# A change to a kernel

A Trainium2 kernel in raw Bass for eight cores. Each change is traced through the code before it is run; then its result is given, and at the end why.

## The inputs

From the reference program:

~~~python
kernel_name = 'mk_seq_preln_d1_jaxref_1024_b08b44'
~~~

The reference program's inputs, by name, type and shape, before any split over the cores:

~~~text
L0_attn_x: float32 [8, 2048, 1024]
L0_attn_Wq: float32 [1024, 1024]
L0_attn_Wk: float32 [1024, 1024]
L0_attn_Wv: float32 [1024, 1024]
L0_attn_Wo: float32 [1024, 1024]
L0_ffn_g1: float32 [1024]
L0_ffn_Wq: float32 [1024, 1024]
L0_ffn_Wdkv: float32 [1024, 512]
L0_ffn_Wuk: float32 [512, 1024]
L0_ffn_Wuv: float32 [512, 1024]
L0_ffn_Wo: float32 [1024, 1024]
L0_ffn_g2: float32 [1024]
L0_ffn_gate_w: float32 [1024, 8]
L0_ffn_w1: float32 [8, 1024, 2048]
L0_ffn_w2: float32 [8, 2048, 1024]
~~~

## The kernel

This version passes the check below. Parts that the changes do not touch are left out, as marked.

~~~python
import numpy as np
from contextlib import ExitStack
import concourse.bass as bass
import concourse.mybir as mybir
from concourse.bass import broadcast_tensor_aps
from concourse.bass_utils import run_bass_kernel_spmd
F32 = mybir.dt.float32
BF16 = mybir.dt.bfloat16
AF = mybir.ActivationFunctionType
ALU = mybir.AluOpType
AX = mybir.AxisListType
I32 = mybir.dt.int32
U32 = mybir.dt.uint32
Row = bass.IndirectOffsetOnAxis
S, D, H, DH, LAT, NE, ED = 2048, 1024, 16, 64, 512, 8, 2048
NT = S // 128
KD = D // 128
KL = LAT // 128
KH = ED // 128
NB, NA = 39, 20
BLOCK = [i // 2 if i % 2 == 0 else NB - 1 - i // 2 for i in range(NB)]
ORDER = [0, 7, 1, 6, 2, 5, 3, 4]
SKIP = 1 << 20
EPS_LN, EPS_PF, EPS_RMS = 1e-5, 1e-6, 1e-6
SEMS = (
    "dX0", "dX1", "dX2", "dX3", "dX4", "dX5", "dX6", "dX7", "dX8", "dX9", "dX10", "dX11", "dX12", "dX13", "dX14", "dX15",
    "dWk", "dWv", "dWq", "dG1", "dG2", "dGw", "dWdkv", "dWo", "dWq2", "dWuk", "dWuv", "dWo2", "dPad",
    "dCast0", "dCast7", "dCastA", "dCastB", "dYs", "dYr0", "dYr1", "dYr2", "dYr3", "dOut0", "dOut1", "dZ0", "dZ1", "dZg0", "dZg1", "dZg2", "dZg3",
    "dFirst0", "dFirst1", "dFirst2", "dFirst3", "dW1A0", "dW1A1", "dW1B0", "dW1B1", "dW2A0", "dW2A1", "dW2B0", "dW2B1", "dY",
    "v_cst", "v_pad", "v_bn", "v_st", "v_norm", "v_tr", "v_kf", "v_bd0", "v_kvb", "v_qb", "v_qf", "v_rc", "v_r", "v_qs", "v_res",
    "v_pj", "v_on", "v_orc", "v_or", "v_ti", "v_ln2", "v_y", "v_z", "v_logit", "v_rt", "v_oh", "v_gd", "v_pos", "v_bld", "v_sel", "v_meta", "v_tab",
    "v_ev", "v_ysc", "v_qp", "v_sg",
    "a_r", "a_kexp", "a_v", "a_qexp", "a_den", "a_norm", "a_pj", "a_exp", "a_ss", "a_row", "a_z", "a_gx", "a_silu",
    "g_idn", "g_ep", "g_rstd", "g_sel", "g_lc", "g_ln2", "g_ws", "g_vone", "g_mask", "g_sel2", "g_ini", "g_rc", "g_zc", "g_zr", "g_res", "g_nb",
    "t_tr", "t_k", "t_v", "t_kvacc", "t_qg", "t_den", "t_rb", "t_wo", "t_pj", "t_sc", "t_av", "t_wo2",
    "t_ti", "t_logit", "t_rank", "t_cnt", "t_xt", "t_hid", "t_ye",
)
def build():
    nc = bass.Bass("TRN2", target_bir_lowering=False)
    xin = nc.dram_tensor("x", [S, D], F32, kind="ExternalInput").ap()
    out = nc.dram_tensor("out", [S + 128, D], F32, kind="ExternalOutput").ap()
    yd = nc.dram_tensor("yd", [S, D], F32).ap()
    zd = nc.dram_tensor("zd", [S + 128, D], BF16).ap()
    wb1 = nc.dram_tensor("wb1", [NE * 128, KD * ED], BF16).ap()
    wb2 = nc.dram_tensor("wb2", [NE * 128, KH * D], BF16).ap()
# ... lines 46 to 52 left out
    ]:
        wd[name] = nc.dram_tensor(name, shape, F32, kind="ExternalInput").ap()
    accT = nc.alloc_sbuf_tensor("accT", [128, NT * 1024], F32).ap()
    N1 = nc.alloc_sbuf_tensor("N1", [128, 16384], BF16).ap()
    N2 = nc.alloc_sbuf_tensor("N2", [128, 16384], BF16).ap()
    N3 = nc.alloc_sbuf_tensor("N3", [128, 16384], BF16).ap()
    A4 = nc.alloc_sbuf_tensor("A4", [128, 8192], BF16).ap()
    WSb = nc.alloc_sbuf_tensor("WSb", [128, 4096], BF16).ap()
    stg = nc.alloc_sbuf_tensor("stg", [128, 4096], BF16).ap()
    PTb = nc.alloc_sbuf_tensor("PTb", [128, 2048], BF16).ap()
    scrF = nc.alloc_sbuf_tensor("scrF", [128, 1024], F32).ap()
    g2b = nc.alloc_sbuf_tensor("g2b", [128, 1024], BF16).ap()
    g1k = nc.alloc_sbuf_tensor("g1k", [128, 8], F32).ap()
    gwb = nc.alloc_sbuf_tensor("gwb", [128, 64], BF16).ap()
    idn = nc.alloc_sbuf_tensor("idn", [128, 128], BF16).ap()
    cOnes = nc.alloc_sbuf_tensor("cOnes", [128, 128], BF16).ap()
    neg = nc.alloc_sbuf_tensor("neg", [128, 128], BF16).ap()
    cIni = nc.alloc_sbuf_tensor("cIni", [128, 1], F32).ap()
    gts = nc.alloc_sbuf_tensor("gts", [128, 128], F32).ap()
    cst = nc.alloc_sbuf_tensor("cst", [128, 8], F32).ap()
    mv1 = nc.alloc_sbuf_tensor("mv1", [128, 32], F32).ap()
    mv2 = nc.alloc_sbuf_tensor("mv2", [128, 32], F32).ap()
    rs1 = nc.alloc_sbuf_tensor("rs1", [128, 16], F32).ap()
    rs2 = nc.alloc_sbuf_tensor("rs2", [128, 32], F32).ap()
    nb2 = nc.alloc_sbuf_tensor("nb2", [128, 16], F32).ap()
    nb1 = nc.alloc_sbuf_tensor("nb1", [128, 4], F32).ap()
    slotT = nc.alloc_sbuf_tensor("slotT", [128, 640], BF16).ap()
    bst = nc.alloc_sbuf_tensor("bst", [128, 24], F32).ap()
    sm1 = nc.alloc_sbuf_tensor("sm1", [128, 16], F32).ap()
    CONSTS = [EPS_LN, EPS_RMS, 0.0, 1.0, -1.0, -0.5, -0.5, EPS_PF]
# ... lines 83 to 85 left out
    PSQ = nc.alloc_psum_tensor("PSQ", [128, 2048], F32).ap()
    PO0 = nc.alloc_psum_tensor("PO0", [128, 1024], F32).ap()
    PO1 = nc.alloc_psum_tensor("PO1", [128, 1024], F32).ap()
    QB = [PSQ[:, i * 512:(i + 1) * 512] for i in range(4)]
    PO = [PO0, PO1]
    PS4, PS5, PS7 = PO0[:, 0:512], PO0[:, 512:1024], PO1[:, 512:1024]
    PST, PS7b = PO1[:, 0:512].bitcast(BF16), PO1[:, 512:1024].bitcast(BF16)
    SB = [PS4, PS5]
    XB = [PST, PS7b]
    DB = [PS4, PS5, PS7]
# ... lines 96 to 116 left out
    OT = stg.rearrange("p (j n) -> p j n", n=512)
    NP = 4
    PT = [N3[:, 8192 + i * 1024:8192 + (i + 1) * 1024] for i in range(NP)]
    QP = [PTb[:, 0:1024], PTb[:, 1024:2048]]
    OF = N3[:, 0:8192].bitcast(F32).rearrange("p (j n) -> p j n", n=512)
    zb = [WSb[:, 0:1024], WSb[:, 1024:2048]]
    ZT = WSb[:, 2048:3072]
    selA = WSb[:, 3072:4096]
    rt_used = [0]
    def rt_alloc(words, dtype):
        at = 12288 + rt_used[0]
        rt_used[0] += words if dtype is BF16 else 2 * words
        assert rt_used[0] <= 4096
        return N3[:, at:at + words] if dtype is BF16 else N3[:, at:at + 2 * words].bitcast(dtype)
# ... lines 131 to 144 left out
    sel = rt_alloc(40, BF16)
    metaI, gate = rt_alloc(40, I32), rt_alloc(40, F32)
    oD, oH, oL = rt_alloc(512, F32), rt_alloc(512, BF16), rt_alloc(512, BF16)
    SC = [scrF] + [N3[:, 8192 + i * 2048:8192 + (i + 1) * 2048].bitcast(F32) for i in range(2)] + [PTb.bitcast(F32)]
    SG = [N3[:, i * 2048:(i + 1) * 2048].bitcast(F32) for i in range(4)]
    ZB = zb + [selA, stg[:, 0:1024]]
    W1R = [accB[:, 0:16384], N1]
    W2R = [accB[:, 16384:32768], N2]
    zg = [stg[:, i * 1024:(i + 1) * 1024] for i in range(4)]
    xT = [WSb[:, 0:1024], WSb[:, 1024:2048]]
    hidT = [N3[:, 0:2048], N3[:, 2048:4096]]
    ysc = [N3[:, 4096:6144].bitcast(F32), N3[:, 6144:8192].bitcast(F32)]
    padrow = N2[:, 0:2048]
    def acc(t):
        return accT[:, t * 1024:(t + 1) * 1024]
    def acch(t, half):
        return accT[:, t * 1024 + half * 512:t * 1024 + (half + 1) * 512]
    TR_A, TR_B, TR_Z = 0, NT, 2 * NT
    QSEQ = [("q", tg, m) for tg in range(2) for m in range(8)] + [("m", j, h) for j in range(8) for h in range(2)] \
        + [("q", tg, m) for tg in range(2, 4) for m in range(8)]
    PJ = [("c", m, tg) for tg in range(4) for m in range(4)] + [("q", m, tg) for m in range(8) for tg in range(4)] \
        + [("k", m, tg) for m in range(8) for tg in range(4)] + [("v", t, h) for t in range(NT) for h in range(2)]
    def steps_before(g, p):
        return sum(8 * (4 * i + 4) for i in range(g)) + p * (4 * g + 4)
    NSTEP = steps_before(4, 0)
    STEPS = [(g, p, kc) for g in range(4) for p in range(8) for kc in range(4 * g + 4)]
    PLAN = {}
    for _g in (1, 2):
        for _p in range(8):
            _w = [(_g - 1, "fin", j) for j in ([0, 1] if _p == 0 else range(2, 8) if _p == 1 else [])]
            if 4 <= _p:
                _w += [(_g - 1, "zt", _p - 4), (_g - 1, "lg", _p - 4)]
            if 2 <= _p <= 5:
                _w += [(_g - 1, "y", 2 * _p - 4), (_g - 1, "y", 2 * _p - 3)]
            if _g == 2 and _p == 0:
                _w = [(0, "rank", 0)] + _w
            if _g == 2 and _p in (2, 3):
                _w.append((0, "tb", _p - 2))
            _each = -(-len(_w) // (4 * _g + 1))
            for _i, _it in enumerate(_w):
                PLAN.setdefault((_g, _p, 3 + _i // _each), []).append(_it)
    for (_p, _kc), _k, _x in [
        ((0, 3), "rank", 0), ((0, 4), "fin", 0), ((0, 5), "fin", 1), ((0, 6), "fin", 2), ((0, 7), "fin", 3),
        ((0, 8), "fin", 4), ((0, 9), "fin", 5), ((0, 10), "fin", 6), ((0, 11), "fin", 7),
        ((1, 4), "y", 0), ((1, 5), "y", 1), ((1, 9), "tb", 0), ((1, 10), "tb", 1),
        ((2, 4), "y", 2), ((2, 5), "y", 3), ((2, 9), "zt", 0), ((2, 10), "lg", 0), ((2, 11), "y", 4), ((2, 12), "y", 5),
        ((3, 4), "zt", 1), ((3, 5), "lg", 1), ((3, 6), "y", 6), ((3, 7), "y", 7), ((3, 13), "zt", 2), ((3, 14), "lg", 2),
        ((4, 9), "zt", 3), ((4, 10), "lg", 3), ((5, 9), "rank", 0), ((6, 9), "tb", 0), ((6, 10), "tb", 1),
    ]:
        _old = 1 if (_k in ("rank", "tb") and _p < 4) else 2
        PLAN.setdefault((3, _p, _kc), []).append((_old, _k, _x))
    SQUARES = {(1, 12): 8, (2, 8): 9, (3, 3): 10, (3, 11): 11}
    def window(g, p):
        return [it for kc in range(4 * g + 4) for it in PLAN.get((g, p, kc), [])]
    LAST = [(3, "fin", j) for j in range(8)] + [(3, "y", x) for x in range(6)] \
        + [(3, "zt", 0), (3, "lg", 0), (3, "y", 6), (3, "y", 7)] + [(3, k, x) for x in range(1, 4) for k in ("zt", "lg")] \
        + [(3, "rank", 0), (3, "tb", 0), (3, "tb", 1)]
    TI = [it for _g in range(1, 4) for _p in range(8) for it in window(_g, _p)] + LAST
    TIDX = {it: i for i, it in enumerate(TI)}
    stack = ExitStack()
    sm = {n: stack.enter_context(nc.semaphore(n)) for n in SEMS}
    def slot_rows(kq):
        at = kq // 4 * 512
        even, odd = N2q[:, kq % 4 * 2, at:at + 512], N2q[:, kq % 4 * 2 + 1, at:at + 512]
        return even, odd[:, 128:256], odd[:, 0:128]
    def tensor_program(pe):
        def transpose_tile(n, src16):
            if n > 0:
                pe.wait_ge(sm["v_tr"], n)
            for c in range(8):
                ins = pe.matmul(out=PST[:, c * 128:(c + 1) * 128], lhsT=src16[:, c * 128:(c + 1) * 128],
                                rhs=idn, is_transpose=True, start=(c == 0), stop=(c == 7))
            ins.then_inc(sm["t_tr"], 1)
        def kv_tile(t):
            pe.wait_ge(sm["v_kf"], t + 1)
            pe.wait_ge(sm["a_v"], t + 1)
            for j in range(8):
                pe.matmul(out=PO0[:, j * 128:(j + 1) * 128], lhsT=vslot[t % 2][:, j * 128:(j + 1) * 128],
                          rhs=kslot[t % 2][:, j * 128:(j + 1) * 128],
                          start=(t == 0 and j % 4 == 0), stop=(t == NT - 1 and j % 4 == 3))
            for j in range(8):
                ins = pe.matmul(out=PS7[:, j:j + 1], lhsT=kslot[t % 2][:, j * 128:(j + 1) * 128],
                                rhs=cOnes[:, 0:1], start=(t == 0 and j == 0), stop=(t == NT - 1 and j == 7))
            ins.then_inc(sm["t_kvacc"], 1)
# ... lines 229 to 258 left out
        def den_group(tg):
            if tg == 0:
                pe.wait_ge(sm["v_kvb"], 4)
            else:
                pe.wait_ge(sm["a_den"], tg)
            pe.wait_ge(sm["v_qf"], 8 * tg + 8)
            for j in range(8):
                ins = pe.matmul(out=PS7, lhsT=K1B[:, j, :], rhs=N2q[:, j, tg * 512:(tg + 1) * 512],
                                start=(j == 0), stop=(j == 7))
            ins.then_inc(sm["t_den"], 1)
        def scale_pair(tg, j):
            n = 8 * tg + j
            pe.wait_ge(sm["v_r"], tg + 1)
            pe.wait_ge(sm["g_sel"], 2)
            if n >= 2:
                pe.wait_ge(sm["v_qs"], n - 1)
            pe.matmul(out=SB[n % 2], lhsT=selQ[:, j * 128:(j + 1) * 128], rhs=dnH, start=True, stop=False)
            pe.matmul(out=SB[n % 2], lhsT=selQ[:, j * 128:(j + 1) * 128], rhs=dnL, start=False,
                      stop=True).then_inc(sm["t_rb"], 1)
# ... lines 278 to 373 left out
        def weighted(n):
# ... lines 375 to 378 left out
            if kc == 0 and pi >= 2:
                pe.wait_ge(sm["v_on"], pi - 1)
            if kc == 0 and n > 0 and window(*STEPS[n - 1][:2]):
                pe.wait_ge(sm["v_ti"], TIDX[window(*STEPS[n - 1][:2])[-1]] + 1)
            for o in range(2):
                ins = pe.matmul(out=PO[pi % 2][:, o * 512 + off:(o + 1) * 512],
# ... lines 385 to 388 left out
        def tail_item(it, bank, alone):
            tg, kind, x = it
            i = TIDX[it]
            pe.wait_ge(sm["v_ti"], i - (3 if alone else 1)) if i > (3 if alone else 1) else None
            if kind == "fin":
                pe.wait_ge(sm["v_or"], tg + 1)
                pe.matmul(out=bank, lhsT=selA[:, x * 128:(x + 1) * 128], rhs=oH, start=True, stop=False)
                ins = pe.matmul(out=bank, lhsT=selA[:, x * 128:(x + 1) * 128], rhs=oL, start=False, stop=True)
            elif kind == "y":
                pe.wait_ge(sm["v_ti"], TIDX[(tg, "fin", 7)] + 1)
                for j in range(8):
                    ins = pe.matmul(out=bank, lhsT=OT[:, j, (x // 2) * 128:(x // 2 + 1) * 128],
                                    rhs=Wo2[:, j, (x % 2) * 512:(x % 2 + 1) * 512], start=(j == 0), stop=(j == 7))
            elif kind == "zt":
                qt = 4 * tg + x
                if tg < 3:
                    pe.wait_ge(sm["v_z"], qt + 1)
                else:
                    pe.wait_ge(sm["a_z"], x + 1)
                rows = zb[qt % 2] if tg < 3 else ZB[x]
                for c in range(8):
                    ins = pe.matmul(out=bank.bitcast(BF16)[:, c * 128:(c + 1) * 128],
                                    lhsT=rows[:, c * 128:(c + 1) * 128], rhs=idn, is_transpose=True,
                                    start=(c == 0), stop=(c == 7))
            elif kind == "lg":
                pe.wait_ge(sm["v_ti"], TIDX[(tg, "zt", x)] + 1)
                for k in range(KD):
                    ins = pe.matmul(out=bank[:, 0:8], lhsT=ZT[:, k * 128:(k + 1) * 128],
                                    rhs=gwb[:, k * 8:(k + 1) * 8], start=(k == 0), stop=(k == KD - 1))
            elif kind == "rank":
                pe.wait_ge(sm["v_oh"], tg + 1)
                pe.matmul(out=bank[:, 0:32], lhsT=cU, rhs=ohs, start=True, stop=False)
                ins = pe.matmul(out=bank[:, 0:32], lhsT=cOnes, rhs=ohx, start=False, stop=True)
            else:
                pe.wait_ge(sm["v_bld"], 2 * tg + 2)
                n = 512 if x == 0 else 128
                for kq in range(8):
                    ins = pe.matmul(out=bank[:, 0:n], lhsT=slot_rows(kq)[1], rhs=slot_rows(kq)[0 if x == 0 else 2],
                                    start=(kq == 0), stop=(kq == 7))
            ins.then_inc(sm["t_ti"], 1)
        pe.wait_ge(sm["a_pj"], 56)
        pe.wait_ge(sm["v_pj"], 56)
        pe.wait_ge(sm["g_vone"], 2)
        pe.wait_ge(sm["g_mask"], 2)
# ... lines 433 to 437 left out
        for n, (g, p, kc) in enumerate(STEPS):
# ... lines 439 to 442 left out
            if kc == 3 and window(g, p):
                pe.wait_ge(sm["v_on"], 8 * g + p)
            for it in PLAN.get((g, p, kc), []):
                tail_item(it, PO[(p + 1) % 2][:, (TIDX[it] % 2) * 512:(TIDX[it] % 2) * 512 + 512], False)
        pe.wait_ge(sm["a_exp"], NSTEP)
        pe.wait_ge(sm["v_ti"], TIDX[(2, "tb", 1)] + 1)
        for it in LAST:
            tail_item(it, QB[TIDX[it] % 4], True)
            if it == (3, "rank", 0):
                pe.wait_ge(sm["v_on"], 32)
                pe.matmul(out=PS7[:, 0:8], lhsT=cOnes, rhs=cum, start=True, stop=True).then_inc(sm["t_cnt"], 1)
        pe.wait_ge(sm["v_ti"], TIDX[(3, "tb", 1)] + 1)
        pe.wait_ge(sm["v_sel"], 1)
        for j in range(5):
            ins = pe.matmul(out=PS5[:, j * NB:(j + 1) * NB], lhsT=slotT[:, j * 128:(j + 1) * 128], rhs=sel[:, 0:NB],
                            start=(j == 0), stop=(j == 4))
        ins.then_inc(sm["t_cnt"], 1)
        def tokens_transposed(i):
            pe.wait_ge(sm["dZg%d" % (i % 4)], 16 * (i // 4 + 1))
            if i >= 2:
                pe.wait_ge(sm["v_ev"], i - 1)
            for c in range(KD):
                ins = pe.matmul(out=XB[i % 2][:, c * 128:(c + 1) * 128], lhsT=zg[i % 4][:, c * 128:(c + 1) * 128],
                                rhs=idn, is_transpose=True, start=(c == 0), stop=(c == KD - 1))
            ins.then_inc(sm["t_xt"], 1)
        pe.wait_ge(sm["v_meta"], 1)
        pe.wait_ge(sm["a_ss"], NT)
        tokens_transposed(0)
# ... lines 471 to 507 left out
    def vector_program(v):
        def evacuate_transposed(n, dst):
            v.wait_ge(sm["t_tr"], n + 1)
            v.tensor_copy(out=dst, in_=PSTr).then_inc(sm["v_tr"], 1)
# ... lines 512 to 515 left out
        def row_stats(x, n, mv):
            b = bst[:, (n % 2) * 12:(n % 2) * 12 + 12]
            if n >= 2:
                v.wait_ge(sm["v_st"], n - 1)
            v.bn_stats(out=b[:, 0:6], in_=x[:, 0:512]).then_inc(sm["v_bn"], 1)
            v.bn_stats(out=b[:, 6:12], in_=x[:, 512:1024]).then_inc(sm["v_bn"], 1)
            v.wait_ge(sm["v_bn"], 2 * n + 2)
            v.bn_aggr(out=mv, in_=b.rearrange("p (a c) -> p a c", c=6)).then_inc(sm["v_st"], 1)
        def stats1(t):
            v.wait_ge(sm["dX%d" % t], 16)
            row_stats(acc(t), t, mv1[:, 2 * t:2 * t + 2])
        def norm1(t):
            v.wait_ge(sm["g_rstd"], t + 1)
            if t >= 2:
                v.wait_ge(sm["t_tr"], TR_A + t - 1)
            v.tensor_scalar(out=aslot[t % 2], in0=acc(t), scalar1=mv1[:, 2 * t:2 * t + 1], scalar2=rs1[:, t:t + 1],
                            op0=ALU.subtract, op1=ALU.mult).then_inc(sm["v_norm"], 1)
# ... lines 533 to 562 left out
        def reciprocals(tg):
            v.wait_ge(sm["a_den"], tg + 1)
            v.reciprocal(out=dnF, in_=dnF).then_inc(sm["v_rc"], 1)
            v.wait_ge(sm["v_rc"], 2 * tg + 1)
            if tg > 0:
                v.wait_ge(sm["t_rb"], 8 * tg)
            v.tensor_copy(out=dnH, in_=dnF).then_inc(sm["v_rc"], 1)
            v.wait_ge(sm["v_rc"], 2 * tg + 2)
            v.tensor_sub(out=dnL, in0=dnF, in1=dnH).then_inc(sm["v_r"], 1)
        def scaled(tg, j):
            n = 8 * tg + j
            q = N2q[:, j, tg * 512:(tg + 1) * 512]
            v.wait_ge(sm["t_rb"], n + 1)
            v.tensor_tensor(out=q, in0=SB[n % 2], in1=q, op=ALU.mult).then_inc(sm["v_qs"], 1)
# ... lines 577 to 620 left out
            v.tensor_copy(out=dst, in_=src).then_inc(sm["v_pj"], 1)
        rt = [0]
        def after():
            rt[0] += 1
            v.wait_ge(sm["v_rt"], rt[0])
# ... lines 626 to 656 left out
            v.tensor_add(out=ohs, in0=ohk[:, 0:32], in1=ohk[:, 32:64]).then_inc(sm["v_rt"], 1)
            v.tensor_copy(out=ohx[:, 0:8], in_=cum).then_inc(sm["v_rt"], 1)
# ... lines 659 to 664 left out
            v.tensor_add(out=cum, in0=ohx[:, 24:32], in1=ohs[:, 24:32]).then_inc(sm["v_oh"], 1)
        def slots_of(qg, bank):
            v.tensor_add(out=rkE, in0=bank[:, 0:32], in1=eoff).then_inc(sm["v_ti"], 1)
# ... lines 668 to 675 left out
            v.tensor_scalar_add(out=gs, in0=gx, scalar1=1.0).then_inc(sm["v_rt"], 1)
# ... lines 677 to 683 left out
            v.tensor_scalar_add(out=hi, in0=hi, scalar1=12582912.0).then_inc(sm["v_rt"], 1)
            v.tensor_copy(out=g8[:, 0:4], in_=gs).then_inc(sm["v_rt"], 1)
            v.tensor_tensor(out=g8[:, 4:8], in0=gs, in1=gx, op=ALU.mult).then_inc(sm["v_rt"], 1)
            rt[0] += 2
            after()
            v.tensor_scalar_add(out=hi, in0=hi, scalar1=-12582912.0).then_inc(sm["v_rt"], 1)
            v.tensor_copy(out=vals3[:, :, 2], in_=g8).then_inc(sm["v_rt"], 1)
            rt[0] += 1
            after()
            v.scalar_tensor_tensor(out=lo, in0=hi, scalar=-128.0, in1=pos, op0=ALU.mult, op1=ALU.add).then_inc(sm["v_rt"], 1)
            v.tensor_sub(out=gr, in0=g8, in1=vals3[:, :, 2]).then_inc(sm["v_rt"], 1)
# ... lines 695 to 698 left out
            v.tensor_copy(out=vals3[:, :, 1], in_=cTile[:, qg * 8:(qg + 1) * 8]).then_inc(sm["v_rt"], 1)
            v.tensor_copy(out=vals3[:, :, 3], in_=gr).then_inc(sm["v_rt"], 1)
            rt[0] += 2
            after()
            v.tensor_sub(out=gr, in0=gr, in1=vals3[:, :, 3]).then_inc(sm["v_rt"], 1)
            after()
            v.tensor_copy(out=vals3[:, :, 4], in_=gr).then_inc(sm["v_rt"], 1)
            after()
            v.engine_nop().then_inc(sm["v_pos"], 1)
        def slot_table(qg, half):
            at = half * 512
# ... lines 710 to 712 left out
            else:
                v.wait_ge(sm["t_ti"], TIDX[(qg - 1, "tb", 1)] + 1)
            place = N2q[:, 1:8:2, at + 256:at + 384]
            b0, b1 = broadcast_tensor_aps(cIota.rearrange("p (j n) -> p j n", j=1), lo[:, kq].rearrange("p (j n) -> p j n", n=1))
            v.tensor_tensor(out=place, in0=b0, in1=b1, op=ALU.is_equal).then_inc(sm["v_rt"], 1)
            b0, b1 = broadcast_tensor_aps(cIota.rearrange("p (j n) -> p j n", j=1), hi[:, kq].rearrange("p (j n) -> p j n", n=1))
            v.tensor_tensor(out=N2q[:, 1:8:2, at + 128:at + 256], in0=b0, in1=b1, op=ALU.is_equal).then_inc(sm["v_rt"], 1)
# ... lines 720 to 725 left out
            v.tensor_tensor(out=N2q[:, 0:8:2, at:at + 512].rearrange("p j (v n) -> p j v n", v=4), in0=b0, in1=b1,
                            op=ALU.mult).then_inc(sm["v_bld"], 1)
        def pair_out(g, p):
            pi = 8 * g + p
            o = PO[pi % 2]
            v.wait_ge(sm["t_av"], steps_before(g, p) + 4 * g + 4)
            if p == 0:
                if g == 0:
                    v.wait_ge(sm["g_ini"], 3)
                    v.wait_ge(sm["t_pj"], len(PJ))
                else:
                    v.wait_ge(sm["v_or"], g)
            if g > 0:
                v.wait_ge(sm["v_ti"], TIDX[(g - 1, "fin", p)] + 1)
            v.tensor_copy(out=OF[0:64, p, :], in_=o[0:64, 0:512])
            v.tensor_copy(out=OF[64:128, p, :], in_=o[64:128, 512:1024])
            if p == 0:
                v.tensor_scalar_add(out=oD[64:128, :], in0=o[64:128, 0:512], scalar1=cIni[64:128, :])
                v.tensor_scalar_add(out=oD[0:64, :], in0=o[0:64, 512:1024], scalar1=cIni[0:64, :]).then_inc(sm["v_on"], 1)
            else:
                v.wait_ge(sm["v_on"], pi)
                v.tensor_add(out=oD[64:128, :], in0=o[64:128, 0:512], in1=oD[64:128, :])
                v.tensor_add(out=oD[0:64, :], in0=o[0:64, 512:1024], in1=oD[0:64, :]).then_inc(sm["v_on"], 1)
        def group_reciprocals(g):
            v.wait_ge(sm["v_on"], 8 * g + 8)
            v.reciprocal(out=oD, in_=oD).then_inc(sm["v_orc"], 1)
            v.wait_ge(sm["v_orc"], 2 * g + 1)
            if g > 0:
                v.wait_ge(sm["t_ti"], TIDX[(g - 1, "fin", 7)] + 1)
            v.tensor_copy(out=oH, in_=oD).then_inc(sm["v_orc"], 1)
            v.wait_ge(sm["v_orc"], 2 * g + 2)
            v.tensor_sub(out=oL, in0=oD, in1=oH).then_inc(sm["v_or"], 1)
        def pad_queries(pi):
            qg, p = pi // 8, pi % 8
            if pi >= 2:
                q2, p2 = (pi - 2) // 8, (pi - 2) % 8
                v.wait_ge(sm["t_sc"], steps_before(q2, p2) + 4 * q2 + 4)
            v.tensor_copy(out=QP[p % 2][0:64, 0:512], in_=N2q[0:64, p, qg * 512:(qg + 1) * 512])
            v.tensor_copy(out=QP[p % 2][64:128, 512:1024], in_=N2q[64:128, p, qg * 512:(qg + 1) * 512]).then_inc(sm["v_qp"], 1)
        def rows_begin(qt):
            v.wait_ge(sm["dYr%d" % (qt % 4)], 16 * (qt // 4 + 1))
            if qt > 0:
                v.wait_ge(sm["g_res"], qt)
                v.wait_ge(sm["v_z"], qt)
            v.tensor_scalar(out=scrF, in0=A4f[:, qt % 4, :], scalar1=mv2[:, 2 * qt:2 * qt + 1],
                            scalar2=rs2[:, 2 * qt:2 * qt + 1], op0=ALU.subtract, op1=ALU.mult).then_inc(sm["v_ln2"], 1)
            v.wait_ge(sm["v_ln2"], qt + 1)
        def expert_input(qt):
            v.wait_ge(sm["g_zr"], qt + 1)
            v.wait_ge(sm["dG2"], 16)
            v.wait_ge(sm["a_ss"], qt + 1)
            v.scalar_tensor_tensor(out=zb[qt % 2], in0=scrF, scalar=sm1[:, 8 + qt % 2:9 + qt % 2], in1=g2b,
                                   op0=ALU.mult, op1=ALU.mult).then_inc(sm["v_z"], 1)
        def consume(it, bank):
            tg, kind, x = it
            i = TIDX[it]
            if tg < 3 and kind == "y" and x % 2 == 0:
                if x > 0:
                    expert_input(4 * tg + x // 2 - 1)
                rows_begin(4 * tg + x // 2)
            if tg < 3 and kind == "zt" and x == 2:
                expert_input(4 * tg + 3)
            v.wait_ge(sm["t_ti"], i + 1)
            if kind == "fin":
                v.tensor_tensor(out=OT[:, x, :], in0=bank, in1=OF[:, x, :], op=ALU.mult).then_inc(sm["v_ti"], 1)
            elif kind == "y":
                rows = SC[x // 2] if tg == 3 else scrF
                sh = rows[:, (x % 2) * 512:(x % 2 + 1) * 512]
                if tg == 3:
                    v.wait_ge(sm["a_row"], x // 2 + 1)
                v.tensor_add(out=sh, in0=bank, in1=sh).then_inc(sm["v_ti"], 1)
                if tg == 3 and x % 2 == 1:
                    v.wait_ge(sm["v_ti"], i + 1)
                    v.wait_ge(sm["dG2"], 16)
                    v.tensor_tensor(out=SG[x // 2], in0=rows, in1=g2b, op=ALU.mult).then_inc(sm["v_sg"], 1)
            elif kind == "zt":
                v.tensor_copy(out=ZT, in_=bank.bitcast(BF16)).then_inc(sm["v_ti"], 1)
            elif kind == "lg":
                v.tensor_copy(out=gts[:, (4 * tg + x) * 8:(4 * tg + x + 1) * 8], in_=bank[:, 0:8]).then_inc(sm["v_ti"], 1)
                if x == 3:
                    choose(tg)
            elif kind == "rank":
                slots_of(tg, bank)
                slot_table(tg, 0)
                slot_table(tg, 1)
            else:
                cols = slotT[:, 0:512] if x == 0 else slotT[:, 512:640]
                n = 512 if x == 0 else 128
                v.wait_ge(sm["v_ti"], TIDX[(tg, "rank", 0)] + 1)
                v.tensor_add(out=cols, in0=bank[:, 0:n], in1=cols).then_inc(sm["v_ti"], 1)
                if tg == 3 and x == 1:
                    v.wait_ge(sm["v_ti"], i + 1)
        v.wait_ge(sm["g_vone"], 3)
        v.wait_ge(sm["a_pj"], 24)
        v.wait_ge(sm["v_pj"], 24)
        pad_queries(0)
        pad_queries(1)
        for g in range(4):
            for p in range(8):
                pi = 8 * g + p
                if pi > 0:
                    pair_out((pi - 1) // 8, (pi - 1) % 8)
                    if pi + 1 < 32:
                        pad_queries(pi + 1)
                    if p == 0:
                        group_reciprocals(g - 1)
                for it in window(g, p):
                    consume(it, PO[(p + 1) % 2][:, (TIDX[it] % 2) * 512:(TIDX[it] % 2) * 512 + 512])
        pair_out(3, 7)
        group_reciprocals(3)
        for it in LAST[:-2]:
            consume(it, QB[TIDX[it] % 4])
        ge = SG[0][:, 0:312].rearrange("p (b e) -> p b e", e=8)
        gn = SG[0][:, 312:624].rearrange("p (b e) -> p b e", e=8)
        over = SG[0][:, 624:752].rearrange("p (e m) -> p e m", m=16)
        trp = SG[0][:, 752:816].rearrange("p (e m) -> p e m", m=8)
# ... lines 842 to 847 left out
        v.tensor_tensor(out=over, in0=b0, in1=b1, op=ALU.is_gt).then_inc(sm["v_rt"], 1)
# ... lines 849 to 851 left out
        v.tensor_scalar_max(out=nbk, in0=nbk, scalar1=1.0).then_inc(sm["v_rt"], 1)
# ... lines 853 to 855 left out
        v.tensor_tensor(out=trp, in0=b0, in1=b1, op=ALU.mult).then_inc(sm["v_rt"], 1)
# ... lines 857 to 861 left out
        v.tensor_tensor(out=ge, in0=b0, in1=b1, op=ALU.is_ge).then_inc(sm["v_rt"], 1)
        after()
        b0, b1 = broadcast_tensor_aps(ge, nbk.rearrange("p (b e) -> p b e", b=1))
        v.tensor_tensor(out=gn, in0=b0, in1=b1, op=ALU.mult).then_inc(sm["v_rt"], 1)
# ... lines 866 to 869 left out
        v.tensor_scalar_min(out=eW, in0=eb, scalar1=7.0).then_inc(sm["v_rt"], 1)
# ... lines 871 to 874 left out
        v.tensor_tensor(out=eq[:, 1:NA], in0=eW[:, 1:NA], in1=eW[:, 0:NA - 1], op=ALU.is_equal).then_inc(sm["v_rt"], 1)
        v.tensor_tensor(out=eq[:, NA:NB - 1], in0=eW[:, NA:NB - 1], in1=eW[:, NA + 1:NB], op=ALU.is_equal).then_inc(sm["v_rt"], 1)
        rt[0] += 2
        after()
        v.tensor_add(out=t1, in0=t1, in1=cBlk[:, 0:NB]).then_inc(sm["v_rt"], 1)
        after()
        v.tensor_scalar(out=sel[:, 0:NB], in0=t1, scalar1=cPart, scalar2=None, op0=ALU.is_equal).then_inc(sm["v_sel"], 1)
        for it in LAST[-2:]:
            consume(it, QB[TIDX[it] % 4])
        v.memset(eq[:, 0:1], 1.0).then_inc(sm["v_rt"], 1)
        v.memset(eq[:, NB - 1:NB], 1.0).then_inc(sm["v_rt"], 1)
        v.tensor_scalar(out=eW, in0=eW, scalar1=256.0, scalar2=cCol, op0=ALU.mult, op1=ALU.add).then_inc(sm["v_rt"], 1)
        rt[0] += 2
        after()
        v.tensor_scalar_add(out=eW1, in0=eW, scalar1=1.0).then_inc(sm["v_rt"], 1)
# ... lines 890 to 897 left out
        v.tensor_copy(out=mm, in_=PS5[:, 0:5 * NB]).then_inc(sm["v_rt"], 1)
# ... lines 899 to 901 left out
        v.tensor_add(out=gate[:, 0:NB], in0=mm[:, 2 * NB:3 * NB], in1=mm[:, 3 * NB:4 * NB]).then_inc(sm["v_rt"], 1)
        rt[0] += 1
        after()
        v.tensor_scalar_add(out=metaI[:, 0:NB], in0=idx, scalar1=cPad).then_inc(sm["v_meta"], 1)
        v.tensor_add(out=gate[:, 0:NB], in0=gate[:, 0:NB], in1=mm[:, 4 * NB:5 * NB]).then_inc(sm["v_meta"], 1)
        v.wait_ge(sm["v_meta"], 2)
        def tokens_out(i):
            v.wait_ge(sm["t_xt"], i + 1)
            v.tensor_copy(out=xT[i % 2], in_=XB[i % 2]).then_inc(sm["v_ev"], 1)
# ... lines 911 to 933 left out
        def denominators(tg):
            a.wait_ge(sm["t_den"], tg + 1)
            if tg > 0:
                a.wait_ge(sm["v_r"], tg)
            else:
                a.wait_ge(sm["t_kvacc"], NT)
            a.activation(out=dnF, in_=PS7, func=AF.Identity, bias=EPS_PF).then_inc(sm["a_den"], 1)
# ... lines 941 to 974 left out
        def gate_exp(g):
            a.wait_ge(sm["v_gd"], g + 1)
            if g > 0:
                a.wait_ge(sm["v_pos"], g)
            a.activation(out=gx, in_=gd, func=AF.Exp).then_inc(sm["a_gx"], 1)
        def square_sum(qt):
            a.wait_ge(sm["v_ti"], TIDX[(qt // 4, "y", 2 * (qt % 4) + 1)] + 1)
            if qt >= 2:
                a.wait_ge(sm["dZ%d" % (qt % 2)], 16 * (qt // 2))
                a.wait_ge(sm["t_ti"], TIDX[((qt - 2) // 4, "zt", (qt - 2) % 4)] + 1)
                a.wait_ge(sm["g_zr"], qt - 1)
            a.activation(out=zb[qt % 2], in_=scrF, func=AF.Square,
                         accum_out=sm1[:, qt % 2:qt % 2 + 1]).then_inc(sm["a_ss"], 1)
# ... lines 988 to 1032 left out
    def gpsimd_program(g):
# ... lines 1034 to 1039 left out
        def rstd1(t):
            g.wait_ge(sm["v_st"], t + 1)
            if t > 0:
                g.wait_ge(sm["g_rstd"], t)
            g.tensor_scalar_add(out=sm1[:, 4:5], in0=mv1[:, 2 * t + 1:2 * t + 2], scalar1=EPS_LN).then_inc(sm["g_ep"], 1)
            g.wait_ge(sm["g_ep"], t + 1)
            g.tensor_tensor(out=rs1[:, t:t + 1], in0=sm1[:, 4:5], in1=cst[:, 5:6], op=ALU.pow).then_inc(sm["g_rstd"], 1)
        def cast_weights(n):
            e = ORDER[n // 2]
            done = sm["dCast0" if e == 0 else "dCast7" if e == 7 else "dCastA" if n < 12 else "dCastB"]
            if n % 2 == 0:
                for h in range(2):
                    g.dma_start(out=wb1[e * 128:(e + 1) * 128, h * 8192:(h + 1) * 8192].rearrange("p (k n) -> p k n", n=1024),
                                in_=wd["w1"][e][:, h * 1024:(h + 1) * 1024].rearrange("(k p) n -> p k n", p=128)).then_inc(done, 16)
            else:
                g.dma_start(out=wb2[e * 128:(e + 1) * 128, :].rearrange("p (k n) -> p k n", n=D),
                            in_=wd["w2"][e].rearrange("(k p) n -> p k n", p=128)).then_inc(done, 16)
# ... lines 1057 to 1066 left out
        rstd1(3)
        g.dma_start(out=A4r, in_=wd["aWq"].rearrange("(k p) n -> p k n", p=128)).then_inc(sm["dWq"], 16)
        rstd1(4)
        g.dma_start(out=Wdkv, in_=wd["fWdkv"].rearrange("(k p) n -> p k n", p=128)).then_inc(sm["dWdkv"], 16)
        for t in range(5, NT):
            rstd1(t)
            if t in (6, 9, 12):
                cast_weights((6, 9, 12).index(t))
        g.wait_ge(sm["dG1"], 16)
        g.wait_ge(sm["dWdkv"], 16)
        for k in range(KD):
            ins = g.tensor_scalar_mul(out=Wdkv[:, k, :], in0=Wdkv[:, k, :], scalar1=g1k[:, k:k + 1])
        ins.then_inc(sm["g_ws"], 1)
        g.wait_ge(sm["t_k"], NT)
        g.dma_start(out=N3r[:, 0:8, :], in_=wd["aWo"].rearrange("(k p) n -> p k n", p=128)).then_inc(sm["dWo"], 16)
        def selector(dst, done):
            g.memset(dst, 1.0).then_inc(sm[done], 1)
            g.wait_ge(sm[done], 1)
            sel = dst.rearrange("p (j o d) -> p j o d", o=2, d=64)
            g.affine_select(out=sel, in_=sel, pattern=[[-1, 8], [64, 2], [0, 64]], compare_op=ALU.is_equal, fill=0.0,
                            base=-64, channel_multiplier=1).then_inc(sm[done], 1)
        g.wait_ge(sm["t_kvacc"], NT)
        selector(selQ, "g_sel")
        cast_weights(3)
        g.wait_ge(sm["t_qg"], 40)
        cast_weights(4)
        g.wait_ge(sm["t_qg"], 48)
        g.dma_start(out=A4r, in_=wd["fWq"].rearrange("(k p) n -> p k n", p=128)).then_inc(sm["dWq2"], 16)
        for t in range(NT):
            g.wait_ge(sm["v_st"], NT + t + 1)
# ... lines 1097 to 1164 left out
        def input_scale(qt):
            g.wait_ge(sm["a_ss"], qt + 1)
            if qt >= 2:
                if qt < 14:
                    g.wait_ge(sm["v_z"], qt - 1)
                else:
                    g.wait_ge(sm["a_z"], qt - 13)
                g.wait_ge(sm["g_zr"], qt - 1)
            else:
                g.wait_ge(sm["g_lc"], 3 * NT)
            g.tensor_scalar(out=sm1[:, 4 + qt % 2:5 + qt % 2], in0=sm1[:, qt % 2:qt % 2 + 1], scalar1=1.0 / 1024,
                            scalar2=EPS_RMS, op0=ALU.mult, op1=ALU.add).then_inc(sm["g_zc"], 1)
            g.wait_ge(sm["g_zc"], qt + 1)
            g.tensor_tensor(out=sm1[:, 8 + qt % 2:9 + qt % 2], in0=sm1[:, 4 + qt % 2:5 + qt % 2], in1=cst[:, 5:6],
                            op=ALU.pow).then_inc(sm["g_zr"], 1)
        def residual(qt):
            rows = scrF if qt < 12 else SC[qt - 12]
            g.tensor_add(out=A4f[:, qt % 4, :], in0=A4f[:, qt % 4, :], in1=rows).then_inc(sm["g_res"], 1)
        CASTS = {(0, 2): 9, (1, 0): 10, (1, 4): 11, (2, 0): 12, (2, 4): 13, (3, 0): 14, (3, 3): 15}
# ... lines 1184 to 1189 left out
                    residual(4 * (qg - 1) + p - 2)
        for qt in range(8, 12):
            input_scale(qt)
            residual(qt)
        for qt in range(12, NT):
            input_scale(qt)
        for qt in range(12, NT):
            residual(qt)
        def tokens(i):
            if i >= 4:
                g.wait_ge(sm["t_xt"], i - 3)
            g.indirect_dma_start(out=zg[i % 4], out_offset=None, in_=zd,
                                 in_offset=Row(ap=metaI[:, BLOCK[i]:BLOCK[i] + 1], axis=0)).then_inc(sm["dZg%d" % (i % 4)], 16)
        def weights1(i, h):
            b, s = BLOCK[i], i % 2
            g.wait_ge(sm["t_hid"], 4 * (i - 2) + 2 * h + 2)
            g.indirect_dma_start(out=W1R[s][:, h * 8192:(h + 1) * 8192], out_offset=None, in_=wh1,
                                 in_offset=Row(ap=wIdxI[h][:, b:b + 1], axis=0), bounds_check=last_row,
                                 oob_is_err=False).then_inc(sm["dW1%s%d" % ("AB"[s], h)], 16)
        def weights2(i, h):
            b, s = BLOCK[i], i % 2
            g.wait_ge(sm["t_ye"], 2 * (i - 2) + h + 1)
            g.indirect_dma_start(out=W2R[s][:, h * 8192:(h + 1) * 8192], out_offset=None, in_=wh2,
                                 in_offset=Row(ap=wIdxI[h][:, b:b + 1], axis=0), bounds_check=last_row,
                                 oob_is_err=False).then_inc(sm["dW2%s%d" % ("AB"[s], h)], 16)
        last_row = g.to_reg(NE * 256 - 1)
        g.wait_ge(sm["dPad"], 32)
        g.wait_ge(sm["dZ0"], 16 * 8)
        g.wait_ge(sm["dZ1"], 16 * 8)
        g.wait_ge(sm["v_meta"], 1)
        for i in range(3):
            tokens(i)
        g.wait_ge(sm["v_tab"], 2)
        for i in range(NB):
            if i + 3 < NB:
                tokens(i + 3)
            if i + 2 < NB:
                if i == 0:
                    g.wait_ge(sm["dCastA"], 16 * 12)
                elif i == 4:
                    g.wait_ge(sm["dCastB"], 16 * 6)
                weights1(i + 2, 0)
                weights1(i + 2, 1)
                weights2(i + 2, 0)
            g.wait_ge(sm["v_ysc"], 2 * (i + 1))
            if i > 0:
                g.wait_ge(sm["dY"], 16 * i)
            else:
                g.wait_ge(sm["dOut0"], 16 * 8)
                g.wait_ge(sm["dOut1"], 16 * 8)
            g.indirect_dma_start(out=out, out_offset=Row(ap=metaI[:, BLOCK[i]:BLOCK[i] + 1], axis=0), in_=ysc[i % 2],
                                 in_offset=None, compute_op=ALU.add).then_inc(sm["dY"], 16)
            if i + 2 < NB:
                weights2(i + 2, 1)
    def sync_program(y):
        for t in range(NT):
            if t == 2:
                y.wait_ge(sm["dWk"], 16)
            y.dma_start(out=acc(t), in_=xin[t * 128:(t + 1) * 128, :]).then_inc(sm["dX%d" % t], 16)
        y.wait_ge(sm["v_pad"], 1)
        y.dma_start(out=out[S:S + 128, :], in_=padrow.bitcast(F32)).then_inc(sm["dPad"], 16)
        y.dma_start(out=zd[S:S + 128, :], in_=padrow[:, 0:1024]).then_inc(sm["dPad"], 16)
        for t in range(NT):
            y.wait_ge(sm["v_res"], 2 * t + 2)
            y.dma_start(out=yd[t * 128:(t + 1) * 128, :], in_=acc(t)).then_inc(sm["dYs"], 16)
        y.wait_ge(sm["dYs"], 16 * NT)
        def rows_in(qt):
            y.dma_start(out=A4f[:, qt % 4, :], in_=yd[qt * 128:(qt + 1) * 128, :]).then_inc(sm["dYr%d" % (qt % 4)], 16)
        def first1(s):
            e = 7 * s
            y.wait_ge(sm["dCast%d" % e], 48)
            y.dma_start(out=W1R[s].rearrange("p (k n) -> p k n", n=2048),
                        in_=wb1[e * 128:(e + 1) * 128, :].rearrange("p (k n) -> p k n", n=2048)).then_inc(sm["dFirst%d" % (2 * s)], 16)
        def first2(s, h):
            e = 7 * s
            y.dma_start(out=W2R[s][:, h * 8192:(h + 1) * 8192].rearrange("p (k n) -> p k n", n=D),
                        in_=wb2[e * 128:(e + 1) * 128, h * 8192:(h + 1) * 8192].rearrange("p (k n) -> p k n", n=D)).then_inc(sm["dFirst%d" % (2 * s + 1)], 16)
        def store_inputs(qt):
            if qt < 12:
                y.wait_ge(sm["v_z"], qt + 1)
            else:
                y.wait_ge(sm["a_z"], qt - 11)
            y.dma_start(out=zd[qt * 128:(qt + 1) * 128, :], in_=zb[qt % 2] if qt < 12 else ZB[qt - 12]).then_inc(sm["dZ%d" % (qt % 2)], 16)
        def store_rows(qt):
            y.wait_ge(sm["g_res"], qt + 1)
            y.dma_start(out=out[qt * 128:(qt + 1) * 128, :], in_=A4f[:, qt % 4, :]).then_inc(sm["dOut%d" % (qt % 2)], 16)
        y.wait_ge(sm["t_pj"], 48)
        for qt in range(4):
            rows_in(qt)
        for qt in range(12):
            store_inputs(qt)
            store_rows(qt)
            for old in ([qt - 1] if qt % 4 > 0 else []) + ([qt] if qt % 4 == 3 else []):
                y.wait_ge(sm["dOut%d" % (old % 2)], 16 * (old // 2 + 1))
                rows_in(old + 4)
        y.wait_ge(sm["t_av"], steps_before(3, 6))
        first1(0)
        y.wait_ge(sm["t_sc"], NSTEP)
        first1(1)
        y.wait_ge(sm["t_av"], NSTEP)
        first2(0, 0)
        for qt in range(12, NT):
            store_inputs(qt)
        y.wait_ge(sm["t_ti"], TIDX[(3, "y", 7)] + 1)
        first2(0, 1)
        for qt in range(12, NT):
            store_rows(qt)
        y.wait_ge(sm["dZg1"], 16)
        first2(1, 0)
        first2(1, 1)
        y.wait_ge(sm["dY"], 16 * NB)
# ... lines 1301 to 1308 left out
NAMES = {
# ... lines 1310 to 1314 left out
def kernel(**inputs):
    nc = build()
    x = np.ascontiguousarray(np.asarray(inputs["L0_attn_x"], dtype=np.float32))
    wmap = {k: np.ascontiguousarray(np.asarray(inputs[v], dtype=np.float32)) for k, v in NAMES.items()}
    in_maps = [dict(wmap, x=x[i]) for i in range(8)]
    res = run_bass_kernel_spmd(nc, in_maps, core_ids=list(range(8)), trace=False)
    return np.stack([res.results[i]["out"][:S] for i in range(8)], axis=0)
~~~

## The check

Each version is built for the chip and then run in the instruction-level simulator with its race detector on. The run must end, and the outputs must be finite and agree with the reference within bounds. A version can fail by a data race, a semaphore race, a deadlock, NaN or inf, wrong values, a read of memory that it has not written, or a refusal by the build. The simulator fills memory that was never written with NaN and refuses most reads of bytes that still belong to an earlier tile.

## Change 1, to the kernel above

~~~diff
--- before.py
+++ after.py
@@ -28,7 +28,7 @@
     "dCast0", "dCast7", "dCastA", "dCastB", "dYs", "dYr0", "dYr1", "dYr2", "dYr3", "dOut0", "dOut1", "dZ0", "dZ1", "dZg0", "dZg1", "dZg2", "dZg3",
     "dFirst0", "dFirst1", "dFirst2", "dFirst3", "dW1A0", "dW1A1", "dW1B0", "dW1B1", "dW2A0", "dW2A1", "dW2B0", "dW2B1", "dY",
     "v_cst", "v_pad", "v_bn", "v_st", "v_norm", "v_tr", "v_kf", "v_bd0", "v_kvb", "v_qb", "v_qf", "v_rc", "v_r", "v_qs", "v_res",
-    "v_pj", "v_on", "v_orc", "v_or", "v_ti", "v_ln2", "v_y", "v_z", "v_logit", "v_rt", "v_oh", "v_gd", "v_pos", "v_bld", "v_sel", "v_meta", "v_tab",
+    "v_pj", "v_on", "v_od", "v_orc", "v_or", "v_ti", "v_ln2", "v_y", "v_z", "v_logit", "v_rt", "v_oh", "v_gd", "v_pos", "v_bld", "v_sel", "v_meta", "v_tab",
     "v_ev", "v_ysc", "v_qp", "v_sg",
     "a_r", "a_kexp", "a_v", "a_qexp", "a_den", "a_norm", "a_pj", "a_exp", "a_ss", "a_row", "a_z", "a_gx", "a_silu",
     "g_idn", "g_ep", "g_rstd", "g_sel", "g_lc", "g_ln2", "g_ws", "g_vone", "g_mask", "g_sel2", "g_ini", "g_rc", "g_zc", "g_zr", "g_res", "g_nb",
@@ -148,6 +148,7 @@
     SC = [scrF] + [N3[:, 8192 + i * 2048:8192 + (i + 1) * 2048].bitcast(F32) for i in range(2)] + [PTb.bitcast(F32)]
     SG = [N3[:, i * 2048:(i + 1) * 2048].bitcast(F32) for i in range(4)]
     ZB = zb + [selA, stg[:, 0:1024]]
+    ZTL = [ZT, stg[:, 1024:2048]]
     W1R = [accB[:, 0:16384], N1]
     W2R = [accB[:, 16384:32768], N2]
     zg = [stg[:, i * 1024:(i + 1) * 1024] for i in range(4)]
@@ -171,7 +172,10 @@
     PLAN = {}
     for _g in (1, 2):
         for _p in range(8):
-            _w = [(_g - 1, "fin", j) for j in ([0, 1] if _p == 0 else range(2, 8) if _p == 1 else [])]
+            _w = [(_g - 1, "fin", j) for j in (range(2, 8) if _p == 1 else [])]
+            if _p == 0:
+                for _i in range(2):
+                    PLAN[_g, 0, 4 * _g + 2 + _i] = [(_g - 1, "fin", _i)]
             if 4 <= _p:
                 _w += [(_g - 1, "zt", _p - 4), (_g - 1, "lg", _p - 4)]
             if 2 <= _p <= 5:
@@ -184,9 +188,9 @@
             for _i, _it in enumerate(_w):
                 PLAN.setdefault((_g, _p, 3 + _i // _each), []).append(_it)
     for (_p, _kc), _k, _x in [
-        ((0, 3), "rank", 0), ((0, 4), "fin", 0), ((0, 5), "fin", 1), ((0, 6), "fin", 2), ((0, 7), "fin", 3),
-        ((0, 8), "fin", 4), ((0, 9), "fin", 5), ((0, 10), "fin", 6), ((0, 11), "fin", 7),
-        ((1, 4), "y", 0), ((1, 5), "y", 1), ((1, 9), "tb", 0), ((1, 10), "tb", 1),
+        ((0, 3), "rank", 0), ((0, 9), "fin", 0), ((0, 10), "fin", 1), ((0, 11), "fin", 2), ((0, 12), "fin", 3),
+        ((0, 13), "fin", 4), ((0, 14), "fin", 5), ((1, 3), "fin", 6), ((1, 4), "fin", 7),
+        ((1, 5), "y", 0), ((1, 6), "y", 1), ((1, 9), "tb", 0), ((1, 10), "tb", 1),
         ((2, 4), "y", 2), ((2, 5), "y", 3), ((2, 9), "zt", 0), ((2, 10), "lg", 0), ((2, 11), "y", 4), ((2, 12), "y", 5),
         ((3, 4), "zt", 1), ((3, 5), "lg", 1), ((3, 6), "y", 6), ((3, 7), "y", 7), ((3, 13), "zt", 2), ((3, 14), "lg", 2),
         ((4, 9), "zt", 3), ((4, 10), "lg", 3), ((5, 9), "rank", 0), ((6, 9), "tb", 0), ((6, 10), "tb", 1),
@@ -196,8 +200,8 @@
     SQUARES = {(1, 12): 8, (2, 8): 9, (3, 3): 10, (3, 11): 11}
     def window(g, p):
         return [it for kc in range(4 * g + 4) for it in PLAN.get((g, p, kc), [])]
-    LAST = [(3, "fin", j) for j in range(8)] + [(3, "y", x) for x in range(6)] \
-        + [(3, "zt", 0), (3, "lg", 0), (3, "y", 6), (3, "y", 7)] + [(3, k, x) for x in range(1, 4) for k in ("zt", "lg")] \
+    LAST = [(3, "fin", j) for j in range(8)] + [(3, "y", x) for x in range(8)] + [(3, "zt", 0)] \
+        + [it for x in range(1, 4) for it in ((3, "zt", x), (3, "lg", x - 1))] + [(3, "lg", 3)] \
         + [(3, "rank", 0), (3, "tb", 0), (3, "tb", 1)]
     TI = [it for _g in range(1, 4) for _p in range(8) for it in window(_g, _p)] + LAST
     TIDX = {it: i for i, it in enumerate(TI)}
@@ -412,8 +416,9 @@
                                     start=(c == 0), stop=(c == 7))
             elif kind == "lg":
                 pe.wait_ge(sm["v_ti"], TIDX[(tg, "zt", x)] + 1)
+                zt = ZT if tg < 3 else ZTL[x % 2]
                 for k in range(KD):
-                    ins = pe.matmul(out=bank[:, 0:8], lhsT=ZT[:, k * 128:(k + 1) * 128],
+                    ins = pe.matmul(out=bank[:, 0:8], lhsT=zt[:, k * 128:(k + 1) * 128],
                                     rhs=gwb[:, k * 8:(k + 1) * 8], start=(k == 0), stop=(k == KD - 1))
             elif kind == "rank":
                 pe.wait_ge(sm["v_oh"], tg + 1)
@@ -737,9 +742,16 @@
                     v.wait_ge(sm["v_or"], g)
             if g > 0:
                 v.wait_ge(sm["v_ti"], TIDX[(g - 1, "fin", p)] + 1)
+            if p == 7:
+                v.wait_ge(sm["v_on"], pi)
+                v.tensor_add(out=oD[64:128, :], in0=o[64:128, 0:512], in1=oD[64:128, :])
+                v.tensor_add(out=oD[0:64, :], in0=o[0:64, 512:1024], in1=oD[0:64, :]).then_inc(sm["v_od"], 1)
+                group_reciprocals(g)
             v.tensor_copy(out=OF[0:64, p, :], in_=o[0:64, 0:512])
-            v.tensor_copy(out=OF[64:128, p, :], in_=o[64:128, 512:1024])
-            if p == 0:
+            copied = v.tensor_copy(out=OF[64:128, p, :], in_=o[64:128, 512:1024])
+            if p == 7:
+                copied.then_inc(sm["v_on"], 1)
+            elif p == 0:
                 v.tensor_scalar_add(out=oD[64:128, :], in0=o[64:128, 0:512], scalar1=cIni[64:128, :])
                 v.tensor_scalar_add(out=oD[0:64, :], in0=o[0:64, 512:1024], scalar1=cIni[0:64, :]).then_inc(sm["v_on"], 1)
             else:
@@ -747,7 +759,7 @@
                 v.tensor_add(out=oD[64:128, :], in0=o[64:128, 0:512], in1=oD[64:128, :])
                 v.tensor_add(out=oD[0:64, :], in0=o[0:64, 512:1024], in1=oD[0:64, :]).then_inc(sm["v_on"], 1)
         def group_reciprocals(g):
-            v.wait_ge(sm["v_on"], 8 * g + 8)
+            v.wait_ge(sm["v_od"], g + 1)
             v.reciprocal(out=oD, in_=oD).then_inc(sm["v_orc"], 1)
             v.wait_ge(sm["v_orc"], 2 * g + 1)
             if g > 0:
@@ -787,6 +799,7 @@
                 expert_input(4 * tg + 3)
             v.wait_ge(sm["t_ti"], i + 1)
             if kind == "fin":
+                v.wait_ge(sm["v_on"], 8 * tg + x + 1)
                 v.tensor_tensor(out=OT[:, x, :], in0=bank, in1=OF[:, x, :], op=ALU.mult).then_inc(sm["v_ti"], 1)
             elif kind == "y":
                 rows = SC[x // 2] if tg == 3 else scrF
@@ -799,7 +812,9 @@
                     v.wait_ge(sm["dG2"], 16)
                     v.tensor_tensor(out=SG[x // 2], in0=rows, in1=g2b, op=ALU.mult).then_inc(sm["v_sg"], 1)
             elif kind == "zt":
-                v.tensor_copy(out=ZT, in_=bank.bitcast(BF16)).then_inc(sm["v_ti"], 1)
+                if tg == 3 and x >= 2:
+                    v.wait_ge(sm["t_ti"], TIDX[(3, "lg", x - 2)] + 1)
+                v.tensor_copy(out=ZT if tg < 3 else ZTL[x % 2], in_=bank.bitcast(BF16)).then_inc(sm["v_ti"], 1)
             elif kind == "lg":
                 v.tensor_copy(out=gts[:, (4 * tg + x) * 8:(4 * tg + x + 1) * 8], in_=bank[:, 0:8]).then_inc(sm["v_ti"], 1)
                 if x == 3:
@@ -827,12 +842,9 @@
                     pair_out((pi - 1) // 8, (pi - 1) % 8)
                     if pi + 1 < 32:
                         pad_queries(pi + 1)
-                    if p == 0:
-                        group_reciprocals(g - 1)
                 for it in window(g, p):
                     consume(it, PO[(p + 1) % 2][:, (TIDX[it] % 2) * 512:(TIDX[it] % 2) * 512 + 512])
         pair_out(3, 7)
-        group_reciprocals(3)
         for it in LAST[:-2]:
             consume(it, QB[TIDX[it] % 4])
         ge = SG[0][:, 0:312].rearrange("p (b e) -> p b e", e=8)
@@ -1070,8 +1082,8 @@
         g.dma_start(out=Wdkv, in_=wd["fWdkv"].rearrange("(k p) n -> p k n", p=128)).then_inc(sm["dWdkv"], 16)
         for t in range(5, NT):
             rstd1(t)
-            if t in (6, 9, 12):
-                cast_weights((6, 9, 12).index(t))
+            if t in (6, 9):
+                cast_weights((6, 9).index(t))
         g.wait_ge(sm["dG1"], 16)
         g.wait_ge(sm["dWdkv"], 16)
         for k in range(KD):
@@ -1087,6 +1099,7 @@
                             base=-64, channel_multiplier=1).then_inc(sm[done], 1)
         g.wait_ge(sm["t_kvacc"], NT)
         selector(selQ, "g_sel")
+        cast_weights(2)
         cast_weights(3)
         g.wait_ge(sm["t_qg"], 40)
         cast_weights(4)
@@ -1193,8 +1206,6 @@
             residual(qt)
         for qt in range(12, NT):
             input_scale(qt)
-        for qt in range(12, NT):
-            residual(qt)
         def tokens(i):
             if i >= 4:
                 g.wait_ge(sm["t_xt"], i - 3)
@@ -1219,6 +1230,8 @@
         g.wait_ge(sm["v_meta"], 1)
         for i in range(3):
             tokens(i)
+        for qt in range(12, NT):
+            residual(qt)
         g.wait_ge(sm["v_tab"], 2)
         for i in range(NB):
             if i + 3 < NB:
@@ -1231,6 +1244,8 @@
                 weights1(i + 2, 0)
                 weights1(i + 2, 1)
                 weights2(i + 2, 0)
+            if i + 2 < NB:
+                weights2(i + 2, 1)
             g.wait_ge(sm["v_ysc"], 2 * (i + 1))
             if i > 0:
                 g.wait_ge(sm["dY"], 16 * i)
@@ -1239,8 +1254,6 @@
                 g.wait_ge(sm["dOut1"], 16 * 8)
             g.indirect_dma_start(out=out, out_offset=Row(ap=metaI[:, BLOCK[i]:BLOCK[i] + 1], axis=0), in_=ysc[i % 2],
                                  in_offset=None, compute_op=ALU.add).then_inc(sm["dY"], 16)
-            if i + 2 < NB:
-                weights2(i + 2, 1)
     def sync_program(y):
         for t in range(NT):
             if t == 2:
~~~

### Trace

1. Hunks in order.
   - `SEMS` gains `v_od`.
   - `ZTL = [ZT, stg[:, 1024:2048]]` is new.
   - `PLAN`: for g=1,2 the items fin 0 and fin 1 go to kc 4g+2 and 4g+3 of (g,0). For g=3, fin 0..5 go to (0,9..14), fin 6,7 to (1,3),(1,4), and y 0,1 to (1,5),(1,6).
   - `LAST`: y 0..7, zt0, zt1, lg0, zt2, lg1, zt3, lg2, lg3, rank, tb, tb.
   - `lg` reads `ZTL[x % 2]` for tg=3.
   - `pair_out` at p=7 adds into oD, increments `v_od`, runs `group_reciprocals(g)`, then copies OF and increments `v_on`.
   - `group_reciprocals` waits on `v_od`; its two calls in the main program go.
   - `consume`: fin waits on `v_on`; zt writes `ZTL`, behind a wait when x>=2.
   - `cast_weights(2)` moves later.
   - `residual(12..15)` moves after `tokens(0..2)`.
   - `weights2(i + 2, 1)` moves before the `v_ysc` wait.

2. Semaphore space. The list totals 59 with prefix d, 36 with v, 13 with a, 16 with g and 19 with t, which makes 143. One more is 144, below the 256 that the Trainium skill's overview gives.

3. Does PLAN still hold every item once? For (1,0), `_w` is empty, `_each` is 0 and the inner loop does not run, so nothing divides by it. PLAN[1,0,6] and [1,0,7] hold fin 0 and 1. For (2,0), rank lands at kc 3 and fins at 10 and 11. With p=1, six fins at g=1 give `_each` 2 and kc 3,4,5; at g=2 they give `_each` 1 and kc 3..8. For g=3, all of fin 0..7 and y 0..7 are present. `TI` is built by kc order, so `TIDX` agrees with PE issue order and with the vector's `consume` order.

4. Can an item at the last kc collide with the next pair's accumulation? Items of (1,0) use PO1, and pair pi=9 accumulates in PO1. `weighted` at kc==0 waits `v_ti` for `TIDX[window(...)[-1]] + 1`, hence for fin 1's consumption. Lines 439 to 442 are left out, but no `weighted` call can follow the printed end of the loop, which goes straight to `a_exp`; the loop body must thus reach step NSTEP-1 itself. The guard sits inside `weighted`, so its bank is protected by value. Could the wait hang through weighted being issued ahead of its step? A call ahead by one step would place pair 9's kc 0 before the kc 7 item and wait for an item not issued. The hidden lines decide that, and it is left open as a small risk; `weighted(n)` with the loop's own n is the natural reading.

5. Bank ownership at the start of a window. PE at kc 3 waits `v_on` >= 8g+p. For (1,0) that is 8, which pair 7 raises. At p=7 the increment now sits on `copied`, the last read of `o`: the two adds precede it, the first OF copy precedes it, and the second carries it. ScalarE and VectorE queues are strict FIFO by the PSUM page, and the increment fires at completion. `weighted` for pi=9 needs `v_on` >= 8, the same event. So PO1 is not overwritten before its last reader finishes.

6. The oD chain at p=7, g=0: `v_on` >= 7 covers pair 6's add; the adds end in `v_od`=1; `group_reciprocals(0)` waits 1; reciprocal gives `v_orc` 1, oH gives 2, oL gives `v_or` 1. For g=3, pi=31 waits `v_on` 31 and `v_od` reaches 4. The vector page warns that DRAIN does not cover same-engine read-after-write, and each dependent step has its wait. Next group's p=0 write of oD waits `v_or` >= g. The second add touches partitions 0..63, the first 64..127, so they do not read each other's result.

7. Does pulling the reciprocals earlier close a cycle? At g=1 the oH copy waits `t_ti` for (0,fin,7), which PE issues in (1,1), and the vector consumed that window long before pair_out(1,7). At g=3 it waits for (2,fin,7), issued in (3,1) at kc 4. Neither depends on `v_on` of pair 7. No cycle.

8. fin reads OF. Formerly `v_or` implied all of OF; now OF[:,7] is copied after `v_or`. The added `v.wait_ge(sm["v_on"], 8 * tg + x + 1)` asks for 8 at x=7, g=0, which is that copy. In reverse, pair_out(g,p) overwrites OF[:,p] after `v_ti` fin p: pair_out(3,0) needs fin 0, consumed in window (3,0); pair_out(3,1) needs fin 1, in the same window; pair_out(3,6) needs fin 6, in window (3,1). Each is consumed before its caller.

9. Is `stg[:, 1024:2048]` free when zt1 fills it? It is OT[:, 2:4]. Readers are y 0..7, all ahead of zt1 on PE; matmuls complete in program order by the PSUM page, and the copy waits `t_ti` for zt1. ZB[3] is stg 0:1024, disjoint. The next writer after the `zt` items is `tokens(1)` into zg[1], behind `v_meta` 1, raised after the vector consumed lg3 and both tb items.

10. Two-slot rotation: zt2 rewrites ZT after `t_ti` for lg0, and zt3 rewrites the stg slot after lg1. Both lg items precede on PE. lg waits `v_ti` past its own zt. QB slots rotate by four with `v_ti` >= i-3, so the reordering keeps each bank's consumer ahead.

11. Does LAST's new order deadlock? zt0 now follows y6 and y7 and waits `a_z` 1. y items need `a_row`, which the printed code does not tie to zt0. `input_scale(14)` waits `a_z` 1, after input_scale 12 and 13. The scalar program is partly left out.

12. Moved residuals. `tokens(0..2)` have no `t_xt` wait; the preceding waits are `dPad`, `dZ0`, `dZ1`, `v_meta`. dZ comes from `store_inputs`, which precedes `store_rows` on sync, so gpsimd does not wait on its own residuals. `store_rows(12..15)` then waits `g_res` 13..16, and `dZg1` follows; tokens(1) was issued already. `dOut` at i==0 follows. Are the rows still intact that late? SC is scrF, N3 8192..12287 and PTb; printed expert buffers hidT and ysc take N3 0..8191, xT takes WSb 0..2047, weights N1, N2 and accB. No printed line overwrites SC or A4f. The expert part of the scalar and vector programs is left out, so a scratch use cannot be excluded there.

13. `weights2(i + 2, 1)` waits `t_ye` >= 2i+2. Scatter i-1 was already issued in the prior trip, so ysc reuse for block i can proceed and t_ye can reach that value; at i=0 it needs 2, which needs no scatter. At i=36, block 38 is the last. W2R's upper half is rewritten only after that same count, as before.

14. cast_weights(2) is expert 7's wb1, two increments on `dCast7`; n=3 adds the third, giving the 48 that `first1(1)` awaits. `dCastA` from n=4..11 stays 12 DMAs.

15. Weighing: no fault is established. The riskiest new access is zt1's write into `stg[:, 1024:2048]` over OT, closed by `v.wait_ge(sm["t_ti"], i + 1)` behind the reordered y items. The residual delay past `v_meta` rests partly on hidden lines. The forecast is a pass, with a race on a late SC row or a hang as the remaining risks.

Verdict before the run: it passes the check (chance of passing: 80 in 100).

### Result

The version passed the check.

## Why change 1 passed

A near version deadlocked:

~~~text
DeadlockException: Deadlock detected!
simulate(): machine quiescent with 5 timeline(s) still parked — deadlock:
  Core 0: DVE waits for an instruction of its own.
  Core 0: DVE is stuck at I-14388 (EventSemaphore, just before kernel.py:747): v_ti (Sem179) is 0 and must be >= 1. DVE I-14398 (TensorTensor, kernel.py:800) would add 1, but comes 10 instructions after this wait, on the same engine; 107 more instructions would add to it.
[cut]
~~~

From that version to this one:

~~~diff
--- before.py
+++ after.py
@@ -173,5 +173,8 @@
     for _g in (1, 2):
         for _p in range(8):
-            _w = [(_g - 1, "fin", j) for j in range(8) if _p == 1]
+            _w = [(_g - 1, "fin", j) for j in (range(2, 8) if _p == 1 else [])]
+            if _p == 0:
+                for _i in range(2):
+                    PLAN[_g, 0, 4 * _g + 2 + _i] = [(_g - 1, "fin", _i)]
             if 4 <= _p:
                 _w += [(_g - 1, "zt", _p - 4), (_g - 1, "lg", _p - 4)]
~~~

The tightest place is when group 0's fin 0 is consumed. `pair_out(1,0)` overwrites `OF[:, 0]`, so it first waits `v_ti` for `TIDX[(g - 1, "fin", p)] + 1`, which is 1. The vector program calls it at the top of trip (1,1), before that trip's `consume` loop. Fin 0 must therefore sit in window (1,0). `PLAN[_g, 0, 4 * _g + 2 + _i] = [(_g - 1, "fin", _i)]` puts it there, at kc 6.

The near version put all eight fins at `_p == 1`. Fin 0's `consume` then followed the wait on the same in-order queue. The message says so: `v_ti` is 0, must be at least 1, and the TensorTensor that would raise it comes 10 instructions later. The code gives the same 10: four OF/oD instructions, three of `pad_queries`, two waits, then the multiply. The 107 others match 27 items times 4 groups, less one.

The deciding rule, from code and message: an in-order engine cannot wait for its own later increment. The PSUM page states the VectorE queue is strict FIFO. Before the change, `[0, 1] if _p == 0` kept fin 0 in window (p=0). Fin 1 alone could have stayed in (1,1), since `pair_out(1,1)` runs in trip (1,2) (not run).

On a chip. No chip run of this version is shown, and a pass in the simulator leaves that open.

The trace in hindsight. The forecast was right. Step 8 came closest to the decisive point: it matched each `OF[:, p]` overwrite with the window that consumes fin p. However, it worked only group 3 with numbers; groups 1 and 2, whose plan is what differs in the near version (which stopped in group 1), were placed in step 3 but never tested against `pair_out(1,0)`. Steps 4, 11 and 12 leaned on left-out lines: the position of `weighted`, the `a_row`/`a_z` link, and late scratch use of the SC rows. In the simulator, the pass settles that none of these hangs, races or spoils a value there.

To carry over. When work items are moved to later windows, check for every group that each wait in the same engine's program comes after the item that raises its semaphore, beginning with the first pair that reuses the buffer.
